# A change to a kernel

A Trainium2 kernel in Tile for eight cores. Each change is traced through the code before it is run; then its result is given, and at the end why.

## The inputs

From the reference program:

~~~python
kernel_name = 'mk_sandwich_d1_jaxref_r8_60c4e7'
~~~

The reference program's inputs, by name, type and shape, before any split over the cores:

~~~text
L0_attn_x: bfloat16 [2, 1024, 128]
L0_attn_Wq: bfloat16 [128, 1024]
L0_attn_Wk: bfloat16 [128, 1024]
L0_attn_Wv: bfloat16 [128, 1024]
L0_attn_Wo: bfloat16 [1024, 128]
L0_attn_bo: bfloat16 [128]
L0_attn_rel_pos_bias: bfloat16 [16, 128]
L0_ffn_Wfc_s: bfloat16 [128, 512]
L0_ffn_bfc_s: bfloat16 [512]
L0_ffn_Wproj_s: bfloat16 [512, 128]
L0_ffn_bproj_s: bfloat16 [128]
L0_ffn_Wr: bfloat16 [128, 8]
L0_ffn_Wfc: bfloat16 [8, 128, 512]
L0_ffn_bfc: bfloat16 [8, 512]
L0_ffn_Wproj: bfloat16 [8, 512, 128]
L0_ffn_bproj: bfloat16 [8, 128]
~~~

## The kernel

This version passes the check below.

~~~python
import functools
import numpy as np
import concourse.bass as bass
from concourse import mybir
ACT = mybir.ActivationFunctionType
ALU = mybir.AluOpType
F32, F16, BF16, U32, I32 = mybir.dt.float32, mybir.dt.float16, mybir.dt.bfloat16, mybir.dt.uint32, mybir.dt.int32
CORES = ("core_a", "core_b", "hbm")
GROUPS = [list(range(8))]
EPS = 1e-5
def input_shard_spec():
    return {
        "L0_attn_Wq": (None, CORES),
        "L0_attn_Wk": (None, CORES),
        "L0_attn_Wv": (None, CORES),
        "L0_attn_rel_pos_bias": (CORES, None),
    }
def segments(par):
    def seg(j, off=0):
        c0 = (j + 1 - par) // 2
        return (j, c0, off)
    if par == 0:
        return [[seg(0)], [seg(2), seg(6, 384)], [seg(1), seg(5, 384)], [seg(3), seg(4, 256)]]
    return [[seg(0)], [seg(2), seg(6, 384)], [seg(1)], [seg(3), seg(7, 384)], [seg(4), seg(5, 256)]]
ORDER = [segments(0), segments(1)]
PAIRS = [[0, 1], [2, 3], [4, 5], [6, 8], [7]]
POOL_EM = {(0, 0), (0, 1), (1, 0), (1, 1), (1, 2)}
ACT_EV = {("q", 2)}
POOL_PP = (4, 5, 6, 8, 7)
SLOTS = {"S": 2, "m": 4}
FILL = 0.8
MM = 0.000513
def av_parts(par, b):
    k = len(ORDER[par])
    if (par, b) == (1, 1):
        return [((0, 1), 0, 4), ((2, 3), 0, 3), ((2, 3), 3, 4), ((2, 3), 4, 5)]
    return [((0, 1), 0, k), ((2,), 0, k), ((3,), 0, k)]
def graph():
    g = {}
    def add(key, eng, dur, deps, alloc=None, uses=(), row=False):
        g[key] = (eng, dur, list(deps), alloc, list(uses), row)
    for key, t in (("QK0", 8.5), ("xT0", 7.2), ("xTa", 10.3), ("E", 9.6), ("Wo", 14.0), ("Wf", 16.5), ("Wp", 23.0)):
        add((key,), "X", t, [])
    add(("pj", "v", 0), "PE", 0.28, [("xT0",)], "m")
    add(("ev", "v", 0), "DVE", 0.6, [("pj", "v", 0)], None, [("pj", "v", 0)])
    for n, gr in [("k", 1), ("q", 2), ("k", 2), ("v", 1), ("k", 3), ("q", 1), ("v", 2), ("v", 3), ("q", 3)]:
        add(("pj", n, gr), "PE", 0.28, [("xTa",)], "m")
        act = (n, gr) in ACT_EV
        add(("ev", n, gr), "ACT" if act else "DVE", 0.48 if act else 0.6, [("pj", n, gr)], None, [("pj", n, gr)])
    src = lambda n, gr: ("QK0",) if gr == 0 and n != "v" else ("ev", n, gr)
    prev = None
    for par in range(2):
        for b in range(2):
            for bi, bank in enumerate(ORDER[par]):
                js = [j for (j, _, _) in bank]
                deps = [src("k", 2 * b + j % 2) for j in js] + [src("q", 2 * b + par)] + ([prev] if prev else [])
                cols = sum((4 - c0) * 128 for (_, c0, _) in bank)
                q, e, m = ("qk", par, b, bi), ("ex", par, b, bi), ("em", par, b, bi)
                add(q, "PE", cols * MM, deps, "S", (), True)
                add(e, "ACT", 0.905, [q], None, [q])
                single = len(bank) == 1
                pool = (par, bi) in POOL_EM
                add(m, "Pool" if pool else "DVE", (0.625 if single else 1.105) if pool else (0.335 if not single else 0.335),
                    [e, ("E",)])
                prev = q
            first = {}
            for k, (cs, b0, b1) in enumerate(av_parts(par, b)):
                need, cnt, vg = [], 0, set()
                for bi in range(b0, b1):
                    for (j, _, _) in ORDER[par][bi]:
                        c = sum(j <= 2 * c_ + par for c_ in cs)
                        if c:
                            cnt += 2 * c
                            need.append(("em", par, b, bi))
                            vg.add(("ev", "v", 2 * b + j % 2))
                a = ("av", par, b, k)
                cp = cs[0] // 2
                if cp not in first:
                    first[cp] = [a]
                    add(a, "PE", cnt * 0.034, need + list(vg), "m")
                else:
                    add(a, "PE", cnt * 0.034, need + list(vg) + [first[cp][-1]], None, [first[cp][0]])
                    first[cp].append(a)
            for cp in range(2):
                add(("nr", par, b, cp), "DVE", 0.56, [first[cp][-1]], None, [first[cp][0]])
                add(("ot", par, b, cp), "PE", 0.14, [("nr", par, b, cp)], "m")
                add(("oc", par, b, cp), "DVE", 0.2, [("ot", par, b, cp)], None, [("ot", par, b, cp)])
        add(("sd", par), "Pool", 0.12, [("oc", par, b, cp) for b in range(2) for cp in range(2)])
        add(("ld", par), "X", 2.2, [("sd", par)])
    for e in range(10):
        pool = e in POOL_PP
        dur = 0.1 if e == 9 else (1.105 if pool else 0.335)
        add(("pp", e), "Pool" if pool else "DVE", dur, [("Wf",)])
    last = None
    for u in range(2):
        K = lambda n: (n, u)
        add(K("wo"), "PE", 0.62, [("ld", u), ("Wo",)], "m")
        add(K("s1"), "DVE", 0.62, [K("wo")], None, [K("wo")])
        add(K("p1"), "Pool", 0.505, [K("s1")])
        add(K("c1"), "DVE", 0.26, [K("s1")], None, [K("wo")])
        add(K("x1"), "DVE", 0.26, [K("c1"), K("p1")])
        add(K("s2"), "DVE", 0.62, [K("x1")])
        add(K("p2"), "Pool", 0.505, [K("s2")])
        add(K("c2"), "DVE", 0.2, [K("s2")])
        add(K("xn"), "DVE", 0.2, [K("c2"), K("p2")])
        add(K("tp"), "PE", 0.07, [K("xn")], "m")
        add(K("xT"), "DVE", 0.135, [K("tp")], None, [K("tp")])
        add(K("rm"), "PE", 0.03, [K("xT"), ("pp", 9)], "m")
        add(K("rt"), "DVE", 0.75, [K("rm")], None, [K("rm")])
        add(K("rg"), "ACT", 0.1, [K("rt")])
        add(K("ga"), "DVE", 0.95, [K("rg")])
        add(K("gt"), "PE", 0.07, [K("ga")], "m")
        add(K("gc"), "DVE", 0.135, [K("gt")], None, [K("gt")])
        for pr, es in enumerate(PAIRS):
            n = len(es)
            add(("up", u, pr), "PE", 0.225 * n, [K("xT")] + [("pp", e) for e in es] + ([("up", u, pr - 1)] if pr else []), "S")
            dur = 0.051 + 0.427 * n + (1.28 if u == 0 and pr == 0 else 0)
            deps = [("up", u, pr)] + ([("ex", 1, 1, 4)] if u == 0 else [])
            add(("ge", u, pr), "ACT", dur, deps, None, [("up", u, pr)])
            add(("dn", u, pr), "PE", 0.225 * n + (0.07 if 8 in es else 0), [("ge", u, pr), ("Wp",)] + ([K("gc")] if 8 in es else []), "m")
            add(("ac", u, pr), "DVE", 0.27 * n + 0.12 * (n - 1), [("dn", u, pr), K("ga")] + ([("ac", u, pr - 1)] if pr else []), None, [("dn", u, pr)])
        add(K("s3"), "DVE", 0.62, [("ac", u, 4)])
        add(K("p3"), "Pool", 0.505, [K("s3")])
        add(K("c3"), "DVE", 0.2, [K("s3")])
        add(K("z"), "DVE", 0.26, [K("c3"), K("p3")])
        add(K("so"), "Pool", 0.12, [K("z")])
        add(K("go"), "X", 2.2, [K("so")])
        add(K("do"), "X", 3.2, [K("go")])
    return g
BONUS = {}
EPS_T = 0.1
LAT = {("DVE", "DVE"): 0.125, ("PE", "PE"): 0.0, ("ACT", "ACT"): 0.0, ("Pool", "Pool"): 0.1}
def bonus(key):
    k = key[0]
    if k in ("av", "nr", "ot", "oc", "em") and key[1] == 0 or k == "sd" and key[1] == 0:
        return BON_A
    if k in ("wo", "s1", "p1", "c1", "x1", "s2", "p2", "c2", "xn", "tp", "xT", "rm", "rt", "rg", "ga", "gt", "gc", "up", "ge", "dn", "ac") and key[1] == 0:
        return BON_H
    return 0.0
BON_A, BON_H = 5.0, 0.0
def plan(start):
    g = graph()
    lat = lambda a, b: 0.0 if "X" in (a, b) else LAT.get((a, b), 0.19)
    succ = {k: [] for k in g}
    users = {k: [] for k in g}
    for k, (_, _, deps, _, uses, _) in g.items():
        for d in deps:
            succ[d].append(k)
        for t in uses:
            users[t].append(k)
    prio = {}
    def tail(k):
        if k not in prio:
            prio[k] = g[k][1] + max([tail(s) + lat(g[k][0], g[s][0]) for s in succ[k]], default=0.0)
        return prio[k]
    for k in g:
        tail(k)
    prio = {k: v + bonus(k) for k, v in prio.items()}
    free = dict(start)
    end, beg, order = {}, {}, []
    opened = {"S": [], "m": []}
    rowmode = False
    todo = list(g)
    while todo:
        cand = []
        for k in todo:
            eng, dur, deps, alloc, uses, row = g[k]
            if any(d not in end for d in deps):
                continue
            t = max([end[d] + lat(g[d][0], eng) for d in deps], default=0.0)
            if alloc:
                o = opened[alloc]
                if len(o) >= SLOTS[alloc]:
                    old = o[-SLOTS[alloc]]
                    if any(x not in end for x in users[old]):
                        continue
                    t = max([t] + [end[x] + 0.19 for x in users[old]])
            if eng != "X":
                t = max(t, free[eng])
                if eng == "PE" and row != rowmode:
                    t += 0.1
            cand.append((t, k))
        assert cand, todo
        t0 = min(c[0] for c in cand)
        e0 = {g[k][0] for t, k in cand if t <= t0 + 1e-9}
        pick = max(((prio[k], -t, k) for t, k in cand if g[k][0] in e0 and t <= t0 + (EPS_T if g[k][0] != "X" else 0)), key=lambda z: z[:2])
        k = pick[2]
        t = -pick[1]
        eng, dur, deps, alloc, uses, row = g[k]
        beg[k], end[k] = t, t + dur
        if eng != "X":
            free[eng] = t + dur
        if eng == "PE":
            rowmode = row
        if alloc:
            opened[alloc].append(k)
        order.append(k)
        todo.remove(k)
    return order, beg, end, g
START = {"PE": 8.3, "ACT": 8.55, "DVE": 8.5, "Pool": 8.4}
def kernel(tc, ins, outs):
    nc = tc.nc
    x = ins["L0_attn_x"][:, :, :].rearrange("b t d -> (b t) d")
    out = outs[0][:, :, :].rearrange("b t d -> (b t) d")
    cst = np.zeros((128, 136), dtype=np.float16)
    cst[:, 0:128] = np.eye(128)
    cst[:, 128:136] = np.arange(8)
    cst_d = nc.inline_tensor(cst, name="cst_c")
    toep = nc.dram_tensor("toep", [2, 128, 384], F16)
    items = []
    H = {}
    def at(t, fn, *a):
        items.append((t, len(items), fn, a))
    with tc.sbuf_pool(name="sb", bufs=1) as sb, tc.sbuf_pool(name="wk", bufs=6) as wk, \
            tc.psum_pool(name="psS", bufs=2) as psS, tc.psum_pool(name="psM", bufs=4) as psM:
        T = lambda shape, dt, name: sb.tile(shape, dt, name=name)
        X0 = T([128, 4, 128], BF16, "X0")
        xq = T([128, 2, 128], BF16, "xq")
        W = {n: T([128, 128], BF16, "W" + n) for n in "qkv"}
        cs = T([128, 136], F16, "cs")
        eye = cs[:, 0:128]
        iota = T([128, 8], F32, "iota")
        rel = T([2, 128], BF16, "rel")
        Wo = T([128, 8, 128], BF16, "Wo")
        bo = T([1, 128], BF16, "bo")
        Wfr = T([128, 4616], BF16, "Wfr")
        Wfb = T([128, 4616], BF16, "Wfb")
        Wfc = T([128, 4616], F16, "Wfc")
        bpr = T([9, 128], BF16, "bpr")
        Wps = T([128, 4, 128], BF16, "Wps")
        Wpe = T([128, 8, 4, 128], BF16, "Wpe")
        Wf = lambda e: Wfc[:, e * 512:(e + 1) * 512]
        Wp = lambda e: Wps[:, :, :] if e == 8 else Wpe[:, e, :, :]
        ones = T([1, 128], BF16, "ones")
        gf = T([2, 384], F16, "gf")
        nb = T([2, 1], F32, "nb")
        E = T([128, 2, 2, 128], F16, "E")
        dsrc = T([128, 256], F16, "dsrc")
        junk = T([128, 1], F32, "junk")
        QT = [T([128, 4, 128], F16, f"QT{g}") for g in range(4)]
        KT = [T([128, 4, 128], F16, f"KT{g}") for g in range(4)]
        V1 = [T([128, 4, 2, 65], F16, f"V{g}") for g in range(4)]
        xT0 = T([128, 4, 128], F16, "xT0")
        xTo = T([128, 2, 128], F16, "xTo")
        xTa = T([128, 8, 2, 128], F16, "xTa")
        recv = [T([128, 8, 128], F16, f"recv{p}") for p in range(2)]
        send = [T([128, 8, 128], F16, f"send{p}") for p in range(2)]
        gath = [T([128, 8, 128], BF16, f"gath{p}") for p in range(2)]
        osend = [T([128, 128], BF16, f"osend{p}") for p in range(2)]
        def loads_a():
            nc.scalar.dma_start(out=X0[:], in_=x[0:1024, :].rearrange("(i q p) d -> q p i d", q=2, p=128)[0])
            pid = nc.sync.partition_id()
            nc.sync.dma_start(out=xq[:], in_=x[bass.ds(pid * 256, 256), :].rearrange("(u p) d -> p u d", p=128))
            nc.scalar.dma_start(out=rel[:], in_=ins["L0_attn_rel_pos_bias"][:, :])
            nc.scalar.dma_start(out=cs[:], in_=cst_d[:, :])
            nc.scalar.dma_start(out=W["q"][:], in_=ins["L0_attn_Wq"][:, :])
            nc.scalar.dma_start(out=W["k"][:], in_=ins["L0_attn_Wk"][:, :])
            nc.sync.dma_start(out=W["v"][:], in_=ins["L0_attn_Wv"][:, :])
            nc.scalar.activation(junk[:], dsrc[:, 0:1], ACT.Exp)
        def hold():
            nc.vector.memset(Wfr[:, 0:1], 0.0)
        def loads_b():
            q = nc.sync
            Wfc_d, Wfs_d, Wr_d = ins["L0_ffn_Wfc"], ins["L0_ffn_Wfc_s"], ins["L0_ffn_Wr"]
            q.dma_start(out=Wo[:], in_=ins["L0_attn_Wo"][:, :].rearrange("(r p) d -> p r d", p=128))
            q.dma_start(out=Wfr[1:128, 0:4096].rearrange("p (e h) -> p e h", e=8),
                        in_=Wfc_d[:, 1:128, :].rearrange("e d h -> d e h"))
            q.dma_start(out=Wfb[1:128, 0:4096].rearrange("p (e h) -> p e h", e=8),
                        in_=Wfc_d[:, 0:1, :].rearrange("e d h -> d e h").to_broadcast([127, 8, 512]))
            q.dma_start(out=Wfr[0:1, 0:4096], in_=ins["L0_ffn_bfc"][:, :].rearrange("(o e) h -> o (e h)", o=1))
            q.dma_start(out=Wfr[1:128, 4096:4608], in_=Wfs_d[1:128, :])
            q.dma_start(out=Wfr[0:1, 4096:4608], in_=ins["L0_ffn_bfc_s"][:].rearrange("(o h) -> o h", o=1))
            q.dma_start(out=Wfr[1:128, 4608:4616], in_=Wr_d[1:128, :])
            q.dma_start(out=Wfb[1:128, 4096:4608], in_=Wfs_d[0:1, :].to_broadcast([127, 512]))
            q.dma_start(out=Wfb[1:128, 4608:4616], in_=Wr_d[0:1, :].to_broadcast([127, 8]))
            q.dma_start(out=bo[:], in_=ins["L0_attn_bo"][:].rearrange("(o d) -> o d", o=1))
            q.dma_start(out=bpr[0:8, :], in_=ins["L0_ffn_bproj"][:, :])
            q.dma_start(out=bpr[8:9, :], in_=ins["L0_ffn_bproj_s"][:].rearrange("(o d) -> o d", o=1))
            q.dma_start(out=Wpe[:], in_=ins["L0_ffn_Wproj"][:, :, :].rearrange("e (p c) d -> p e c d", c=4))
            q.dma_start(out=Wps[:], in_=ins["L0_ffn_Wproj_s"][:, :].rearrange("(p c) d -> p c d", c=4))
        def prep(eng, lo, hi):
            eng.tensor_tensor(Wfc[:, lo:hi], Wfr[:, lo:hi], Wfb[:, lo:hi], ALU.subtract)
        mh = T([128, 8], F32, "mh")
        xn2 = [T([128, 128], F16, f"xn2{u}") for u in range(2)]
        def setup():
            nc.vector.memset(dsrc[:], 0.25)
            nc.gpsimd.memset(gf[:, 0:127], 0.0)
            nc.gpsimd.memset(gf[:, 255:384], 1.0)
            nc.gpsimd.memset(mh[:], -0.5)
            for u in range(2):
                nc.gpsimd.memset(xn2[u][:, 0:1], 1.0)
            nc.gpsimd.memset(ones[:], 1.0)
            for g in range(4):
                nc.gpsimd.memset(V1[g][:, :, :, 64:65], 1.0)
            nc.vector.memset(Wfb[0:1], 0.0)
            nc.vector.memset(Wfr[0:1, 4608:4616], 0.0)
        def toeplitz_w():
            nc.vector.tensor_scalar(nb[:], rel[:, 0:1], -1.0 / 64, None, ALU.mult)
            nc.scalar.activation(gf[:, 127:255], rel[:, ::-1], ACT.Exp, bias=nb[:], scale=1.0 / 64)
            nc.sync.dma_start(out=toep[:, :, :], in_=gf[:].unsqueeze(1).to_broadcast([2, 128, 384]))
            for kind in range(2):
                tap = bass.AP(tensor=toep, offset=127 + 128 * (1 - kind),
                              ap=[[383, 128], [128 * 384, 2], [1, 128]])
                nc.sync.dma_start(out=E[:, kind], in_=tap)
        at(0.0, setup)
        at(0.1, loads_a)
        at(2.3, toeplitz_w)
        def dummy(n, cols=256):
            d = psM.tile([128, 512], F32, name="dum", tag="m")
            for _ in range(n):
                nc.tensor.matmul(d[:, 0:cols], dsrc[:, 0:128], dsrc[:, 0:cols], start=True, stop=True)
        st = T([128, 6, 6], F32, "st")
        mv = T([128, 6, 2], F32, "mv")
        ve = T([128, 6], F32, "ve")
        rs = T([128, 6], F32, "rs")
        nm = T([128, 6], F32, "nm")
        xn0 = T([128, 6, 128], F16, "xn0")
        blk = lambda i: X0[:, i, :] if i < 4 else xq[:, i - 4, :]
        def ln1_stats(lo, hi):
            for i in range(lo, hi):
                nc.vector.bn_stats(st[:, i, :], blk(i))
            for i in range(lo, hi):
                nc.vector.bn_aggr(mv[:, i, :], st[:, i, :])
            nc.vector.tensor_scalar(ve[:, lo:hi], mv[:, lo:hi, 1], EPS, None, ALU.add)
            nc.gpsimd.tensor_tensor(rs[:, lo:hi], ve[:, lo:hi], mh[:, lo:hi], ALU.pow)
        def ln1_norm(lo, hi):
            for i in range(lo, hi):
                nc.vector.tensor_scalar(xn0[:, i, :], blk(i), mv[:, i, 0:1], rs[:, i:i + 1], ALU.subtract, ALU.mult)
        def ln1_t(lo, hi):
            tp = psM.tile([128, hi - lo, 128], F16, name="tp1", tag="m")
            for i in range(lo, hi):
                nc.tensor.transpose(tp[:, i - lo, :], xn0[:, i, :], eye)
            if lo:
                nc.vector.tensor_copy(xTo[:], tp[:])
            else:
                nc.scalar.activation(xT0[:], tp[:], ACT.Copy)
        gaps = {}
        cur = [None]
        def fill(region):
            n = int(max(0.0, gaps.get(cur[0], 0.0) - 0.25) / 0.131 * FILL)
            w = min(256, region.shape[-1])
            for _ in range(n * 256 // w):
                nc.tensor.matmul(region[:, 0:w], dsrc[:, 0:128], dsrc[:, 0:w], start=True, stop=True)
        def emit(key):
            cur[0] = key
            run[key[0]](*key[1:])
        def xsrc(g, i):
            if g == 0:
                return xT0[:, i, :]
            b, par = g // 2, g % 2
            return xTa[:, 4 * b + i, par, :]
        def xall(g):
            if g == 0:
                return xT0[:, :, :]
            b, par = g // 2, g % 2
            return xTa[:, 4 * b:4 * b + 4, par, :]
        ps = {}
        def psum(key, shape, dt, tag):
            pool = psS if tag == "S" else psM
            ps[key] = pool.tile(shape, dt, name="p" + key[0], tag=tag)
            return ps[key]
        def pj(n, g):
            p = psum(("pj", n, g), [128, 4, 128], F32, "m")
            fill(p[:].rearrange("p a b -> p (a b)"))
            if n == "v":
                for i in range(4):
                    nc.tensor.matmul(p[:, i, :], xsrc(g, i), W["v"][:], start=True, stop=True)
            else:
                nc.tensor.matmul(p[:], W[n][:], xall(g), start=True, stop=True)
        def ev(n, g, act=None):
            p = ps["pj", n, g]
            if n == "v":
                src, dst = p[:].rearrange("p i (h e) -> p i h e", h=2), V1[g][:, :, :, 0:64]
            else:
                src, dst = p[:], (QT if n == "q" else KT)[g][:]
            if act if act is not None else (n, g) in ACT_EV:
                nc.scalar.activation(dst, src, ACT.Copy)
            else:
                nc.vector.tensor_copy(dst, src)
        where = {}
        Sd = {}
        def qk(par, b, bi):
            S = psum(("qk", par, b, bi), [128, 2, 512], F32, "S")
            fill(S[:, 0, :])
            for (j, c0, off) in ORDER[par][bi]:
                n = (4 - c0) * 128
                for h in range(2):
                    hs = slice(64 * h, 64 * h + 64)
                    nc.tensor.matmul(S[:, h, off:off + n], KT[2 * b + j % 2][hs, j // 2, :],
                                     QT[2 * b + par][hs, c0:4, :].rearrange("p a b -> p (a b)"), start=True, stop=True)
        def ex(par, b, bi):
            P = sb.tile([128, 2, 512], F16, name=f"P{par}{b}{bi}")
            nc.scalar.activation(P[:], ps["qk", par, b, bi][:], ACT.Exp, scale=1.0 / 64)
            Sd["P", par, b, bi] = P
            for (j, c0, off) in ORDER[par][bi]:
                where[par, b, j] = (P, c0, off)
        def em(par, b, bi):
            P = Sd["P", par, b, bi]
            bank = ORDER[par][bi]
            eng = nc.gpsimd if (par, bi) in POOL_EM else nc.vector
            kinds = [1 if j % 2 == par else 0 for (j, _, _) in bank]
            if len(bank) == 1:
                pv, ev = P[:, :, 0:128], E[:, kinds[0]]
            else:
                off = bank[1][2]
                pv = P[:].rearrange("p h (s q) -> p h s q", s=512 // 128)[:, :, 0:off // 128 + 1:off // 128, :]
                if kinds[0] == kinds[1]:
                    ev = E[:, kinds[0]].unsqueeze(2).to_broadcast([128, 2, 2, 128])
                else:
                    ev = E[:].rearrange("p k h q -> p h k q")
            eng.tensor_tensor(pv, pv, ev, ALU.mult)
        def av(par, b, k):
            parts = av_parts(par, b)
            cs_, b0, b1 = parts[k]
            cp = cs_[0] // 2
            lead = min(i for i, p_ in enumerate(parts) if p_[0][0] // 2 == cp)
            first = k == lead
            if first:
                ps["O", par, b, cp] = psum(("av", par, b, k), [128, 2, 2, 65], F32, "m")
                fill(ps["O", par, b, cp][:].rearrange("p a b c -> p (a b c)"))
            O = ps["O", par, b, cp]
            for c in cs_:
                js = [j for bank in ORDER[par][b0:b1] for (j, _, _) in bank if j <= 2 * c + par]
                for h in range(2):
                    for j in js:
                        P, c0, off = where[par, b, j]
                        o = off + (c - c0) * 128
                        nc.tensor.matmul(O[:, c % 2, h, :], P[:, h, o:o + 128], V1[2 * b + j % 2][:, j // 2, h, :],
                                         start=first, stop=True, skip_group_check=True)
                        first = False
        def nr(par, b, cp):
            O = ps["O", par, b, cp]
            r = wk.tile([128, 2, 2, 1], F32, name="r")
            nc.vector.reciprocal(r[:], O[:, :, :, 64:65])
            on = wk.tile([128, 2, 2, 64], F16, name="on")
            nc.vector.tensor_tensor(on[:], O[:, :, :, 0:64], r[:].to_broadcast([128, 2, 2, 64]), ALU.mult)
            Sd["on", par, b, cp] = on
        def ot(par, b, cp):
            on = Sd["on", par, b, cp]
            t = psum(("ot", par, b, cp), [128, 2, 128], F16, "m")
            for c in range(2):
                nc.tensor.transpose(t[:, c, :], on[:, c].rearrange("p h e -> p (h e)"), eye)
        def oc(par, b, cp):
            nc.vector.tensor_copy(send[par][:, 4 * b + 2 * cp:4 * b + 2 * cp + 2, :], ps["ot", par, b, cp][:])
        F = {0: {}, 1: {}}
        LN_SRC = {"1": lambda u: ps["wo", u][:], "2": lambda u: F[u]["x1"][:], "3": lambda u: F[u]["acc"][:]}
        def ln_stats(k, u):
            s6 = wk.tile([128, 6], F32, name="st2")
            m2 = wk.tile([128, 2], F32, name="mv2")
            v2 = wk.tile([128, 1], F32, name="ve2")
            nc.vector.bn_stats(s6[:], LN_SRC[k](u))
            nc.vector.bn_aggr(m2[:], s6[:])
            nc.vector.tensor_scalar(v2[:], m2[:, 1:2], EPS, None, ALU.add)
            F[u]["m" + k], F[u]["v" + k] = m2, v2
        def ln_pow(k, u):
            r2 = wk.tile([128, 1], F32, name="rs2")
            nc.gpsimd.tensor_tensor(r2[:], F[u]["v" + k][:], mh[:, 0:1], ALU.pow)
            F[u]["r" + k] = r2
        def ln_cen(k, u):
            t = wk.tile([128, 128], F32, name="cen")
            nc.vector.tensor_scalar(t[:], LN_SRC[k](u), F[u]["m" + k][:, 0:1], None, ALU.subtract)
            F[u]["t" + k] = t
        def wo(u):
            y = psum(("wo", u), [128, 128], F32, "m")
            fill(y[:])
            nc.tensor.matmul(y[:], ones[:], bo[:], start=True, stop=False)
            for r in range(8):
                nc.tensor.matmul(y[:], recv[u][:, r, :], Wo[:, r, :], start=False, stop=(r == 7))
        def x1(u):
            x1_ = sb.tile([128, 128], F32, name=f"x1{u}")
            nc.vector.scalar_tensor_tensor(x1_[:], F[u]["t1"][:], F[u]["r1"][:], xq[:, u, :], ALU.mult, ALU.add)
            F[u]["x1"] = x1_
        def xn(u):
            nc.vector.tensor_scalar(xn2[u][:, 1:128], F[u]["t2"][:, 1:128], F[u]["r2"][:], None, ALU.mult)
        def tp(u):
            nc.tensor.transpose(psum(("tp", u), [128, 128], F16, "m")[:], xn2[u][:], eye)
        def xT(u):
            xT_ = sb.tile([128, 128], F16, name=f"xT2{u}")
            nc.vector.tensor_copy(xT_[:], ps["tp", u][:])
            F[u]["xT"] = xT_
        def rm(u):
            lp = psum(("rm", u), [128, 8], F32, "m")
            nc.tensor.matmul(lp[:], F[u]["xT"][:], Wfc[:, 4608:4616], start=True, stop=True)
        def rt(u):
            lg = wk.tile([128, 8], F32, name="lg")
            nc.vector.tensor_copy(lg[:], ps["rm", u][:])
            m8 = wk.tile([128, 8], F32, name="m8")
            i8 = wk.tile([128, 8], U32, name="i8")
            nc.vector.max_with_indices(m8[:], i8[:], lg[:])
            fi = wk.tile([128, 2], F32, name="fi")
            nc.vector.tensor_copy(fi[:], i8[:, 0:2])
            d = wk.tile([128, 1], F32, name="d")
            nc.vector.tensor_tensor(d[:], m8[:, 1:2], m8[:, 0:1], ALU.subtract)
            F[u].update(d=d, fi=fi)
        def rg(u):
            th = wk.tile([128, 1], F32, name="th")
            nc.scalar.activation(th[:], F[u]["d"][:], ACT.Tanh, scale=0.5)
            F[u]["th"] = th
        def ga(u):
            th, fi = F[u]["th"], F[u]["fi"]
            g1 = wk.tile([128, 1], F32, name="g1")
            g2 = wk.tile([128, 1], F32, name="g2")
            nc.vector.tensor_scalar(g1[:], th[:], -0.5, 0.5, ALU.mult, ALU.add)
            nc.vector.tensor_scalar(g2[:], th[:], 0.5, 0.5, ALU.mult, ALU.add)
            ga_ = wk.tile([128, 8], F32, name="ga")
            gb = wk.tile([128, 8], F32, name="gb")
            gate = sb.tile([128, 9], F32, name=f"gate{u}")
            gate16 = wk.tile([128, 9], F16, name="gate16")
            nc.vector.tensor_scalar(ga_[:], iota[:], fi[:, 0:1], g1[:], ALU.is_equal, ALU.mult)
            nc.vector.tensor_scalar(gb[:], iota[:], fi[:, 1:2], g2[:], ALU.is_equal, ALU.mult)
            nc.vector.memset(gate[:, 8:9], 1.0)
            nc.vector.tensor_tensor(gate[:, 0:8], ga_[:], gb[:], ALU.add)
            nc.vector.tensor_copy(gate16[:], gate[:])
            F[u].update(gate=gate, gate16=gate16)
        def gt(u):
            nc.tensor.transpose(psum(("gt", u), [9, 128], F16, "m")[:], F[u]["gate16"][:], eye)
        def gc(u):
            gT = sb.tile([9, 128], F16, name=f"gT{u}")
            nc.vector.tensor_copy(gT[:], ps["gt", u][:])
            F[u].update(gT=gT)
        def up(u, pr):
            Hh = psum(("up", u, pr), [128, 2, 512], F32, "S")
            fill(Hh[:, 0, :])
            for k, e in enumerate(PAIRS[pr]):
                for c in range(4):
                    nc.tensor.matmul(Hh[:, k, c * 128:(c + 1) * 128], Wf(e)[:, c::4], F[u]["xT"][:],
                                     start=True, stop=True)
        def ge(u, pr):
            n = len(PAIRS[pr])
            h = wk.tile([128, 2, 512], F16, name="h")
            nc.scalar.activation(h[:, 0:n, :], ps["up", u, pr][:, 0:n, :], ACT.Gelu_apprx_tanh)
            F[u, pr] = h
        def dn(u, pr):
            h = F[u, pr]
            Y = psum(("dn", u, pr), [128, 2, 128], F32, "m")
            fill(Y[:].rearrange("p a b -> p (a b)"))
            for k, e in enumerate(PAIRS[pr]):
                for c in range(4):
                    nc.tensor.matmul(Y[:, k, :], h[:, k, c * 128:(c + 1) * 128], Wp(e)[:, c, :],
                                     start=(c == 0), stop=(c == 3 and e < 8))
                if e == 8:
                    nc.tensor.matmul(Y[:, k, :], F[u]["gT"][:], bpr[:], start=False, stop=True)
        def ac(u, pr):
            Y = ps["dn", u, pr]
            if pr == 0:
                F[u]["acc"] = sb.tile([128, 128], F32, name=f"acc{u}")
            acc = F[u]["acc"]
            for k, e in enumerate(PAIRS[pr]):
                if pr == 0 and k == 0:
                    nc.vector.tensor_scalar(acc[:], Y[:, 0, :], F[u]["gate"][:, e:e + 1], None, ALU.mult)
                elif e == 8:
                    nc.vector.tensor_tensor(acc[:], Y[:, k, :], acc[:], ALU.add)
                else:
                    nc.vector.scalar_tensor_tensor(acc[:], Y[:, k, :], F[u]["gate"][:, e:e + 1], acc[:], ALU.mult, ALU.add)
        def z(u):
            nc.vector.scalar_tensor_tensor(osend[u][:], F[u]["t3"][:], F[u]["r3"][:], F[u]["x1"][:], ALU.mult, ALU.add)
        def do(u):
            nc.sync.dma_start(out=out.rearrange("(r u p) d -> u p r d", r=8, u=2)[u], in_=gath[u][:])
        def pp(e):
            lo, hi = (e * 512, e * 512 + 512) if e < 9 else (4608, 4616)
            prep(nc.gpsimd if e in POOL_PP else nc.vector, lo, hi)
        with tc.collective(replica_groups=GROUPS, sems=5,
                           shared_outs=[xTa[:], recv[0][:], recv[1][:], gath[0][:], gath[1][:]]) as cc:
            s = cc.sems
            def bcast(k, dst, src, wait=True, **kw):
                n = cc.remote_dma_broadcast_einops(dst[:], src[:], remote_sem=s[k], **kw)
                cc.wait_inc(s[k], n, acquire=[dst[:]])
            at(0.5, dummy, 20)
            at(0.6, dummy, 10)
            at(2.7, ln1_stats, 0, 2)
            at(2.8, ln1_stats, 2, 4)
            at(4.3, ln1_norm, 0, 2)
            at(4.7, ln1_stats, 4, 6)
            at(5.3, ln1_norm, 2, 4)
            at(5.7, ln1_t, 0, 4)
            at(5.75, dummy, 2)
            at(6.0, ln1_norm, 4, 6)
            at(6.1, ln1_t, 4, 6)
            at(6.15, lambda: nc.vector.tensor_copy(iota[:], cs[:, 128:136]))
            at(6.9, lambda: bcast(0, xTa, xTo, repeat="R P u F -> S P R u F"))
            at(6.5, pj, "q", 0)
            at(6.51, ev, "q", 0, False)
            at(6.6, pj, "k", 0)
            at(6.61, ev, "k", 0, True)
            at(6.7, dummy, 4)
            at(8.2, hold)
            at(8.25, loads_b)
            def sd(par):
                bcast(1 + par, recv[par], send[par], rearrange="R P S F -> S P R F")
            def so(u):
                bcast(3 + u, gath[u], osend[u], repeat="R P F -> S P R F")
            run = dict(pj=pj, ev=ev, qk=qk, ex=ex, em=em, av=av, nr=nr, ot=ot, oc=oc, sd=sd, so=so, wo=wo, x1=x1,
                       xn=xn, tp=tp, xT=xT, rm=rm, rt=rt, rg=rg, ga=ga, gt=gt, gc=gc, up=up, ge=ge, dn=dn, ac=ac,
                       z=z, do=do, pp=pp)
            for k in "123":
                run["s" + k] = functools.partial(ln_stats, k)
                run["p" + k] = functools.partial(ln_pow, k)
                run["c" + k] = functools.partial(ln_cen, k)
            order, beg, end, g = plan(START)
            idle = START["PE"]
            for key in order:
                if g[key][0] == "PE":
                    gaps[key] = beg[key] - idle
                    idle = end[key]
                if key[0] in run:
                    at(8.3, emit, key)
            with tc.manual_schedule():
                for _, _, fn, a in sorted(items, key=lambda z: (z[0], z[1])):
                    fn(*a)
~~~

## The check

Each version is built for the chip and then run in the instruction-level simulator with its race detector on. The run must end, and the outputs must be finite and agree with the reference within bounds. A version can fail by a data race, a semaphore race, a deadlock, NaN or inf, wrong values, a read of memory that it has not written, or a refusal by the build. The simulator fills memory that was never written with NaN and refuses most reads of bytes that still belong to an earlier tile. Tile gives a tile its slot at its first write; tiles of one tag take their slots in the order in which the code first writes them, while other ready work may be reordered; a deadlock over slots is found when the kernel is built. The race detector takes semaphore waits and drains, with what follows from them, as order. Queue order serves between TensorE's matmuls and transposes, except in the row-tile case below; on another engine it does not order a compute instruction's write after an earlier compute instruction's read, whatever the distance. It also counts as data races, when nothing orders them, two engines on one PSUM bank and 32-partition quadrant, reads included; two matmuls from different row tiles of one tiling mode into one bank and quadrant; and two Pool instructions in which different Q7 cores both read or both write the same 16 partitions, the cores being counted from each operand's start partition. A wait on an engine's compute instruction covers its earlier compute instructions. Most reads of SBUF or PSUM bytes last written under another tensor's name are refused, padding included.

## Change 1, to the kernel above

~~~diff
--- before.py
+++ after.py
@@ -206,7 +206,7 @@
     cst[:, 0:128] = np.eye(128)
     cst[:, 128:136] = np.arange(8)
     cst_d = nc.inline_tensor(cst, name="cst_c")
-    toep = nc.dram_tensor("toep", [2, 128, 384], F16)
+    toep = nc.dram_tensor("toep", [2, 384], F16)
     items = []
     H = {}
     def at(t, fn, *a):
@@ -258,13 +258,15 @@
             nc.sync.dma_start(out=W["v"][:], in_=ins["L0_attn_Wv"][:, :])
             nc.scalar.activation(junk[:], dsrc[:, 0:1], ACT.Exp)
         def hold():
-            nc.vector.memset(Wfr[:, 0:1], 0.0)
+            nc.vector.memset(Wfb[:, 0:1], 0.0)
+        Wfc_d, Wfs_d, Wr_d = ins["L0_ffn_Wfc"], ins["L0_ffn_Wfc_s"], ins["L0_ffn_Wr"]
         def loads_b():
             q = nc.sync
-            Wfc_d, Wfs_d, Wr_d = ins["L0_ffn_Wfc"], ins["L0_ffn_Wfc_s"], ins["L0_ffn_Wr"]
-            q.dma_start(out=Wo[:], in_=ins["L0_attn_Wo"][:, :].rearrange("(r p) d -> p r d", p=128))
             q.dma_start(out=Wfr[1:128, 0:4096].rearrange("p (e h) -> p e h", e=8),
                         in_=Wfc_d[:, 1:128, :].rearrange("e d h -> d e h"))
+            q.dma_start(out=Wo[:], in_=ins["L0_attn_Wo"][:, :].rearrange("(r p) d -> p r d", p=128))
+        def loads_c():
+            q = nc.sync
             q.dma_start(out=Wfb[1:128, 0:4096].rearrange("p (e h) -> p e h", e=8),
                         in_=Wfc_d[:, 0:1, :].rearrange("e d h -> d e h").to_broadcast([127, 8, 512]))
             q.dma_start(out=Wfr[0:1, 0:4096], in_=ins["L0_ffn_bfc"][:, :].rearrange("(o e) h -> o (e h)", o=1))
@@ -297,13 +299,13 @@
         def toeplitz_w():
             nc.vector.tensor_scalar(nb[:], rel[:, 0:1], -1.0 / 64, None, ALU.mult)
             nc.scalar.activation(gf[:, 127:255], rel[:, ::-1], ACT.Exp, bias=nb[:], scale=1.0 / 64)
-            nc.sync.dma_start(out=toep[:, :, :], in_=gf[:].unsqueeze(1).to_broadcast([2, 128, 384]))
+            nc.sync.dma_start(out=toep[:, :], in_=gf[:])
             for kind in range(2):
-                tap = bass.AP(tensor=toep, offset=127 + 128 * (1 - kind),
-                              ap=[[383, 128], [128 * 384, 2], [1, 128]])
+                tap = bass.AP(tensor=toep, offset=127 + 128 * (1 - kind), ap=[[-1, 128], [384, 2], [1, 128]])
                 nc.sync.dma_start(out=E[:, kind], in_=tap)
         at(0.0, setup)
         at(0.1, loads_a)
+        at(0.2, loads_b)
         at(2.3, toeplitz_w)
         def dummy(n, cols=256):
             d = psM.tile([128, 512], F32, name="dum", tag="m")
@@ -584,7 +586,7 @@
             at(6.61, ev, "k", 0, True)
             at(6.7, dummy, 4)
             at(8.2, hold)
-            at(8.25, loads_b)
+            at(8.25, loads_c)
             def sd(par):
                 bcast(1 + par, recv[par], send[par], rearrange="R P S F -> S P R F")
             def so(u):
~~~

### Trace

1. The hunks in order.
 - `toep` shrinks in DRAM from `[2, 128, 384]` to `[2, 384]`, F16.
 - `hold` clears `Wfb[:, 0:1]` instead of `Wfr[:, 0:1]`. The three handles `Wfc_d, Wfs_d, Wr_d` move from `loads_b` to the kernel body. `loads_b` keeps two DMAs, into `Wfr[1:128, 0:4096]` and `Wo`, in swapped order. The other twelve DMAs become `loads_c`.
 - `toeplitz_w` writes `gf` once to `toep` and reads it with `[[-1, 128], [384, 2], [1, 128]]`.
 - `loads_b` is scheduled at 0.2, after `loads_a` at 0.1 and before `toeplitz_w` at 2.3.
 - At 8.25 `loads_c` stands where `loads_b` stood. No PSUM tag, remote semaphore or tile shape changes.

2. The new write of `toep`. `out=toep[:, :], in_=gf[:]` has `[2, 384]` F16 on both sides, with no cast, so the SP queue may carry it. The slowest dim is 2, so two DMA engines carry data, and Tile waits for the full count. `gf` columns 0:127 and 255:384 come from the two Pool memsets, and 127:255 from the Exp activation: 127 + 128 + 129 = 384. All 768 elements are written before the DMA reads them, and Tile traces those accesses under the name `gf`.

3. Do the new taps fetch the same values? The old index was `off + 383 p + 49152 h + q`, which is `49152 h + 384 p + (off - p + q)`: row p of head h, column `off - p + q`. All 128 rows were copies of `gf[h]`. The new index is `off - p + 384 h + q`: row h, column `off - p + q`. The value is the same as long as the column stays in 0..383.
 - kind 0, `off` = 255: p = 0 reads 255..382, p = 64 reads 191..318, p = 127 reads 128..255.
 - kind 1, `off` = 127: p = 0 reads 127..254, p = 64 reads 63..190, p = 127 reads 0..127.
 Columns stay in 0..382. The largest flat index is 384 + 382 = 766 of 768, and the smallest is 0. Nothing crosses into the other head's row and nothing is out of bounds.

4. Is a step of -1 on dim 0 a legal operand? The rule that dim 0 must step exactly one row concerns SBUF and PSUM operands; this one is DRAM, where dims are plain element steps. The SBUF side is `E[:, kind]`, 128 partitions by 2 by 128, stepping partitions in dim 0 only. The last DRAM dim is contiguous at 128 elements, 256 bytes, so each engine gets 8 * 2 = 16 data descriptors, far below 65,535. A source may name an element repeatedly by the DMA page of the Trainium skill, so overlapping windows are allowed. Element alignment of 2 bytes holds for every start. The Trainium skill does not say whether a negative DRAM step is refused in a DMA; a negative step does appear in `rel[:, ::-1]`, although that is an ACT operand. This leaves a small residual doubt about the build.

5. Could the order between the `toep` write and the taps be lost? One queue does not order a DMA's read after an earlier DMA's write, so a semaphore wait is needed here, and Tile draws it from the overlap of the accesses. The write covers 0..767. The true tap ranges are 128..766 and 0..638. Even an extent formed carelessly by summing signed steps gives 255..639 and 127..511, which still overlap the write. Each tap names the handle `toep`, the same one that the write slices. The dependency is therefore present under either reckoning.

6. Early `loads_b`. The DMA writes `Wfr[1:128, 0:4096]` with nothing before it on those bytes. The setup memset `Wfr[0:1, 4608:4616]` lies on partition 0 in other columns. After the change, does any later instruction overwrite loaded columns? The old `hold` would have cleared column 0 of all partitions after the load at 0.2, zeroing weights. The new `hold` names `Wfb`, so that clobber does not occur. `Wo` has one writer and is read only in `wo`.

7. Coverage of `Wfr` after the split. Partition 0: 0:4096 from `bfc`, 4096:4608 from `bfc_s`, 4608:4616 from the memset. Partitions 1..127: 0:4096 in `loads_b`, 4096:4608 and 4608:4616 in `loads_c`. The old memset of column 0 is not needed for coverage, since the bias and weight DMAs both include column 0. No element is left as NaN for `prep`.

8. Coverage of `Wfb`. Setup writes `Wfb[0:1]` as zero. `hold` writes column 0 on all 128 partitions as zero, so partition 0 keeps zero there, and `Wfc[0, 0]` is the bias minus zero. Partitions 1..127 are then overwritten: 0:4096, 4096:4608 and 4608:4616 by the broadcast DMAs. The first of these overlaps column 0 of `hold`, so Tile makes SP wait for that memset. The setup memset and `hold` are both Vector writes of zero to `Wfb[0, 0]`, ordered by Tile's tracking of write after write.

9. Can the moved wait make a cycle? `hold` on Vector sits after the layer-norm work and the `ev` of q; it waits only for the earlier write of `Wfb` and its own queue. The SP queue now runs: `xq`, `Wv`, `Wfr`, `Wo`, the `toep` write, two taps, then the `loads_c` DMA that waits for `hold`. The `toep` write waits for `gf`, which needs `rel` (a DMA from ACT) and Vector's `nb`; neither needs anything behind it on SP. Instructions ahead of `hold` on Vector need X0, `xq`, `cs` and `W["q"]` through PE, all issued before SP's wait. No edge returns.

10. Names. `loads_b` and `loads_c` close over `Wfc_d, Wfs_d, Wr_d`, assigned in `kernel` before either runs. `at(8.25, loads_c)` and `at(0.2, loads_b)` name defined functions. `Wfs_d` and `Wr_d` are used only in `loads_c`. `pp` runs at 8.3, after `loads_c` at 8.25, so every reader is traced after its writers.

11. Other engines. More DMAs in flight early share the 16 engines, which affects time only. Every DMA has its Tile wait; the collective's `shared_outs` and `sems=5` are untouched, and no crossbar transpose is present.

12. Weighing. No step found a certain fault. The riskiest new access is the tap with step -1; its index `off - p + 384 h + q` stays in 0..766 and reproduces the old values, and its wait follows from the overlap with `out=toep[:, :]`. The remaining doubt is a refusal of the negative step by the build. The forecast is a pass.

Verdict before the run: it passes the check (chance of passing: 83 in 100).

### Result

The version was refused by the build.

~~~text
ValueError: I-225: neuron-cc cannot compile the DMA traced at kernel.py:352. Its source access pattern on toep is [[-1, 128], [384, 2], [1, 128]] ([step, count] in elements, after Bass reshaped it to match the other side), starting at element 255. Dim 0 has a step of -1, and only a later dim may step backwards through DRAM. Issue one DMA for each step of dim 0, or copy in forward order and reorder afterwards (a matmul with a flipped identity reverses the partitions of finite values).
~~~

## Trying a fix

The message refuses the tap DMA because dim 0 of its source on `toep` steps by -1. Element 255 is `127 + 128 * (1 - kind)` for kind 0; kind 1 has the same pattern from 127. Change 1 set this off by replacing `[383, 128]` over 128 stored copies with `[-1, 128]` over one copy per head. Step 4 judged the step only by the rules for on-chip operands. A repair that keeps the small `toep` must not step backwards in dim 0 of its DRAM source. Storing `gf` reversed turns column `off - p + q` into `383 - off + p - q`. With `q = 127 - r` this is `256 - off + p + r`, forward in both dims and starting at 1 or 129. The flip of the last dim can then be an on-chip copy, without any matmul. No other printed DMA steps backwards.

~~~diff
--- before.py
+++ after.py
@@ -236,4 +236,5 @@
         nb = T([2, 1], F32, "nb")
         E = T([128, 2, 2, 128], F16, "E")
+        Er = T([128, 2, 2, 128], F16, "Er")
         dsrc = T([128, 256], F16, "dsrc")
         junk = T([128, 1], F32, "junk")
@@ -287,6 +288,6 @@
         def setup():
             nc.vector.memset(dsrc[:], 0.25)
-            nc.gpsimd.memset(gf[:, 0:127], 0.0)
-            nc.gpsimd.memset(gf[:, 255:384], 1.0)
+            nc.gpsimd.memset(gf[:, 0:129], 1.0)
+            nc.gpsimd.memset(gf[:, 257:384], 0.0)
             nc.gpsimd.memset(mh[:], -0.5)
             for u in range(2):
@@ -299,9 +300,11 @@
         def toeplitz_w():
             nc.vector.tensor_scalar(nb[:], rel[:, 0:1], -1.0 / 64, None, ALU.mult)
-            nc.scalar.activation(gf[:, 127:255], rel[:, ::-1], ACT.Exp, bias=nb[:], scale=1.0 / 64)
+            nc.scalar.activation(gf[:, 129:257], rel[:], ACT.Exp, bias=nb[:], scale=1.0 / 64)
             nc.sync.dma_start(out=toep[:, :], in_=gf[:])
             for kind in range(2):
-                tap = bass.AP(tensor=toep, offset=127 + 128 * (1 - kind), ap=[[-1, 128], [384, 2], [1, 128]])
-                nc.sync.dma_start(out=E[:, kind], in_=tap)
+                tap = bass.AP(tensor=toep, offset=1 + 128 * kind, ap=[[1, 128], [384, 2], [1, 128]])
+                nc.sync.dma_start(out=Er[:, kind], in_=tap)
+        def unflip():
+            nc.scalar.activation(E[:], Er[:, :, :, ::-1], ACT.Copy)
         at(0.0, setup)
         at(0.1, loads_a)
@@ -588,4 +591,5 @@
             at(8.2, hold)
             at(8.25, loads_c)
+            at(8.26, unflip)
             def sd(par):
                 bcast(1 + par, recv[par], send[par], rearrange="R P S F -> S P R F")
~~~

Both taps now step by 1, 384 and 1, and their flat indices span 1 to 767 of 768 written elements. The reversed read in `unflip` restores each old value of `E`, and every `em` is traced after it. `Er` adds 1 KiB per partition, which should fit. `unflip` waits for the taps, whose own inputs come earlier on ACT, so no cycle arises. The remaining risk is a second fault hidden by the refusal. Chance of passing: 86 in 100.

The patched version passed the check.

The run confirms that forward taps on the small `toep`, flipped by `unflip`, pass; the patched version was not run on a chip. The patch cures the fault and keeps the change, for `Er` and an ACT copy that makes each `ex` wait for the taps. `graph()` lacks that copy. "only by the rules for on-chip operands" is false: step 4 also named a build refusal. The taps' "own inputs" include Pool memsets and Vector's `nb`.

## Why change 1 failed

The rule that decides the case comes from the message: in a DRAM source pattern dim 0 may not step backwards; only a later dim may. It is a rule about the form of the pattern, so in-bounds indices do not help. What protected these lines before was the stored copies: moving one partition meant one row forward and one column back, 384 - 1 = 383, a forward step.

On a chip. The build refuses this version, so no program exists and nothing reaches a chip.

The trace in hindsight. Step 4 went wrong. It asked the right question, "Is a step of -1 on dim 0 a legal operand?", and still let the doubt shrink to "a small residual doubt". The support that it took from `rel[:, ::-1]` was none: that reverses the last dim of an SBUF operand of ScalarE, while the tap reverses dim 0 of a DMA's DRAM source.

The removed lines held a hint. The passing kernel wrote 128 copies of each row, which let `[383, 128]` walk the skew forwards. A layout 128 times larger than the data needs a reason, and the change removed it in exchange for a negative leading step. That hint does not state the builder's rule, but it should have lowered the confidence.

The index arithmetic in step 3 recounts correctly. The patched version keeps the single copy of each row and moves the reversal into the last dim of an on-chip read, the kind of operand that `rel[:, ::-1]` did support.

To carry over. When a change alters the DRAM source pattern of a DMA, check the sign of the step of dim 0, in the pattern as Bass reshapes it: this builder refuses a backward step there, even with all indices in bounds, while a later dim may step backwards.
